# A change to a kernel

A Trainium2 kernel in raw Bass. Each change is traced through the code before it is run; then its result is given, and at the end why.

## The inputs

The reference program's inputs, by name, type and shape:

~~~text
x: float32 [32, 64, 256]
ctx_512: float32 [32, 1601, 64]
L0_xattn_Wq: float32 [256, 256]
L0_xattn_Wkv_expand: float32 [512, 64]
L0_xattn_Wout: float32 [256, 256]
L0_attn_Wq: float32 [256, 2048]
L0_attn_Wk: float32 [256, 512]
L0_attn_Wv: float32 [256, 512]
L0_attn_Wo: float32 [2048, 256]
L0_ffn_norm_w: float32 [256]
L0_ffn_w_gv: float32 [2048, 256]
L0_ffn_w_out: float32 [256, 1024]
~~~

## The kernel

This version passes the check below. Parts that the changes do not touch are left out, as marked.

~~~python
from contextlib import ExitStack
import numpy as np
import concourse.bass as bass
from concourse import mybir
F32 = mybir.dt.float32
F32R = mybir.dt.float32r
BF16 = mybir.dt.bfloat16
ALU = mybir.AluOpType
ACT = mybir.ActivationFunctionType
AX = mybir.AxisListType
ADD_ALL = bass.bass_isa.ReduceOp.add
P = 128
BATCH, SQ, D = 32, 64, 256
L = 64
ROWS = BATCH * SQ
TILES = ROWS // P
CT = 4
CHUNKS = TILES // CT
CR = CT * P
CB = CR // SQ
KD = D // P
XH, XD = 16, 16
OCT = 8
XV = XD + 1
AH, AG, AD = 16, 4, 128
PAIRS = AH // 2
GH = AH // AG
FH = 4 * D
FK = FH // P
HALF = FH // 2
EPS = 1e-5
QB = 127.0
# ... lines 33 to 40 stand in the diff
def build(nc, x, ctxT, x_wqT, x_wkT, x_wvT, x_woutT, a_wq, a_wk, a_wv, a_wo, f_norm, f_wgvT, f_woutT,
          c_ident, c_causal, c_cosq, c_cosk, out):
    es = ExitStack()
    with es:
        def sb(name, shape, dt=F32):
            return es.enter_context(nc.sbuf_tensor(name, shape, dt))
        def sem(name):
            return es.enter_context(nc.semaphore(name))
        xres = sb("xres", [P, TILES, D])
        ident = sb("ident", [P, P])
        ident_bf = sb("ident_bf", [P, P], BF16)
        causal = sb("causal", [P, SQ])
        cosq = sb("cosq", [P, SQ])
# ... lines 54 to 59 left out
        carrier = sb("carrier", [P, 4 + CHUNKS])
# ... lines 61 to 64 left out
        hT_hi = sb("hT_hi", [P, KD, CR], F32R)
        hT_lo = sb("hT_lo", [P, KD, CR], F32R)
        stage = sb("stage", [P, 2, PIECE])
        wq_hi = sb("wq_hi", [P, KD, AH * AD], F32R)
        wq_lo = sb("wq_lo", [P, KD, AH * AD], F32R)
        wkv_hi = sb("wkv_hi", [P, 2, KD, AG * AD], F32R)
        wkv_lo = sb("wkv_lo", [P, 2, KD, AG * AD], F32R)
        wo_hi = sb("wo_hi", [P, AH, D], F32R)
        wo_lo = sb("wo_lo", [P, AH, D], F32R)
# ... lines 74 to 78 left out
        small = sb("small", [P, 8, 16])
# ... lines 80 to 84 left out
        with ExitStack() as p1:
            def sb1(name, shape, dt=F32):
                return p1.enter_context(nc.sbuf_tensor(name, shape, dt))
# ... lines 88 to 99 left out
        with ExitStack() as p2:
            def sb2(name, shape, dt=F32):
                return p2.enter_context(nc.sbuf_tensor(name, shape, dt))
            kT = sb2("kT", [P, AG, CR])
            vpad = sb2("vpad", [P, 2, CT, AG * AD])
            oT_hi = sb2("oT_hi", [P, 2, GH, CR], F32R)
            oT_lo = sb2("oT_lo", [P, 2, GH, CR], F32R)
# ... lines 107 to 109 left out
        with ExitStack() as p3:
            def sb3(name, shape, dt=F32):
                return p3.enter_context(nc.sbuf_tensor(name, shape, dt))
# ... lines 113 to 116 left out
        psum = es.enter_context(nc.psum_tensor("psum", [P, 8, 512], F32))
# ... lines 118 to 124 left out
        s_norm = sem("norm_weights_loaded")
# ... lines 126 to 138 left out
        s_rstd = sem("rstd_ready")
# ... lines 140 to 164 left out
        p2_hn = sem("p2_rows_normalised")
        p2_hT = sem("p2_rows_transposed")
        p2_hi = sem("p2_hT_hi_ready")
        p2_lo = sem("p2_hT_lo_ready")
        p2_k = sem("p2_k_projected")
        p2_v = sem("p2_v_projected")
        p2_ke = sem("p2_k_in_sbuf")
        p2_ve = sem("p2_v_in_sbuf")
        p2_q = sem("p2_q_projected")
        p2_qe = sem("p2_q_in_sbuf")
        p2_sT = sem("p2_scoresT_ready")
        p2_se = sem("p2_scoresT_in_sbuf")
        p2_s = sem("p2_scores_ready")
        p2_mx = sem("p2_max_ready")
        p2_sh = sem("p2_scores_shifted")
        p2_e = sem("p2_exp_ready")
        p2_rs = sem("p2_sum_steps")
        p2_p = sem("p2_probs_ready")
        p2_pT = sem("p2_probs_transposed")
        p2_pe = sem("p2_probsT_in_sbuf")
        p2_o = sem("p2_pv_ready")
        p2_oh = sem("p2_oT_hi_ready")
        p2_ol = sem("p2_oT_lo_ready")
        p2_w = sem("p2_wo_head_done")
        p2_y = sem("p2_yT_ready")
        p2_ye = sem("p2_yT_in_sbuf")
        p2_yt = sem("p2_y_ready")
        p2_x = sem("p2_residual_updated")
# ... lines 193 to 196 left out
        p3_t = sem("p3_rows_rounded")
# ... lines 198 to 210 left out
        qT1 = qT_sb[:, :].rearrange("p (m r) -> p m r", m=KD)
        qT2 = qT_sb[:, :].rearrange("p (e b q) -> p e b q", e=2, b=CB)
        xwq_raw = pT_sb[:, 0, 0:KD * D].rearrange("p (k n) -> p k n", k=KD)
        sT_sb = sc_sb[:, 0, 0:CR]
        s2_sb = sc_sb[:, 0, CR:2 * CR]
        yT_sb = sc_sb[:, 1, :].rearrange("p (c r) -> p c r", c=KD)
        pT2 = pT_sb[:, :, :].rearrange("p g (t n) -> p g t n", t=CT)
        u_sb = hn
        ur_sb = stage[:, 0, :].rearrange("p (i d) -> p i d", i=2)
        ln_sb = stage[:, 1, :].rearrange("p (i d) -> p i d", i=2)
        def bank(i, n=1):
            return psum[:, i:i + n, :].rearrange("p b n -> p (b n)")
        def f32(ap):
# ... lines 224 to 229 stand in the diff
        def has(c, o):
            return not isinstance(c, int) or 0 <= c * CT + o < TILES
        def k_on_p(w):
            return w.rearrange("(k p) n -> p k n", p=P)
        gv_flat = f_wgvT.rearrange("(p k) n -> p (k n)", p=P)
# ... lines 235 to 238 left out
        att_pieces = [cols(wq_d, (wq_hi, wq_lo), k, n) for k in range(KD) for n in range(0, AH * AD, PIECE)]
        att_pieces += [cols(d, (wkv_hi[:, i], wkv_lo[:, i]), k, 0)
                       for i, d in enumerate((wk_d, wv_d)) for k in range(KD)]
# ... lines 242 to 248 left out
        def transpose(dst, src, idn):
            return nc.tensor.matmul(dst, src, idn, start=True, stop=True, is_transpose=True)
        block = es.enter_context(nc.Block())
        @block.sync
        def _(sp):
# ... lines 254 to 263 left out
            for c in range(CHUNKS):
# ... lines 265 to 267 left out
                for h in range(OCT):
                    rows = slice(h * XD, (h + 1) * XD)
# ... lines 270 to 277 left out
            sp.wait_ge(p1_x, TILES)
            sp.dma_start(norm_w[:, :], f_norm.to_broadcast([P, D])).then_inc(s_norm, 16)
            with sp.Fori(0, CHUNKS) as it:
                sp.wait_ge(p3_y, it * CT + CT)
                sp.dma_start(out_d[:, bass.ds(it * CT, CT), :],
                             xres[:, bass.ds(it * CT, CT), :]).then_inc(s_out, 16)
# ... lines 284 to 338 left out
        def _(act):
# ... lines 340 to 350 left out
            def k_front(c):
                act.wait_ge(p1_k, c + 1)
                nc.scalar.copy(kraw[:, :, :], bank(0, 2)).then_inc(p1_ke, 1)
            def h_front(c):
                act.wait_ge(p1_hT, c + 1)
                nc.scalar.copy(hT_hi[:, :, :], bank(2, 2)).then_inc(p1_hi, 1)
            def q_front(c):
                act.wait_ge(p1_q, c + 1)
                nc.scalar.mul(qT_sb[:, :], bank(2, 2), XD ** -0.5).then_inc(p1_qe, 1)
            def phase_1(it, more):
# ... lines 361 to 363 left out
                act.wait_ge(p1_kbd, (it + 1) * KD * OCT * 16)
# ... lines 365 to 372 left out
                def evacuate_probs(j):
                    act.wait_ge(p1_pT, it * CT + j + 1)
                    nc.scalar.copy(pT_sb[:, j % 2, :], bank(4, 2)).then_inc(p1_pe, 1)
                def evacuate_oT(j):
                    act.wait_ge(p1_oT, it * CT + j + 1)
                    nc.scalar.copy(xoT[:, :, :], psum[:, 7, D:2 * D]).then_inc(p1_oe, 1)
# ... lines 379 to 402 left out
            k_front(0)
            h_front(0)
            q_front(0)
            with act.Fori(0, CHUNKS - 1) as it:
                phase_1(it, True)
            phase_1(CHUNKS - 1, False)
            def h_front(c):
                act.wait_ge(p2_hT, c + 1)
                nc.scalar.copy(hT_hi[:, :, :], bank(0, 2)).then_inc(p2_hi, 1)
            def v_front(c, j):
# ... lines 413 to 471 stand in the diff
                def round_rows(o):
                    t = c * CT + o
                    act.wait_ge(p3_f, FACTORS * t + 2)
                    if has(c, o - 2):
                        act.wait_ge(p3_qT, t - 1)
                    nc.scalar.activation(ur_sb[:, o % 2, :], u_sb[:, o % U, :], ACT.Identity,
                                         bias=round_bias[:, 0:1],
                                         scale=rowf[:, (o - AHEAD) % U, INV:INV + 1]).then_inc(p3_t, 1)
# ... lines 480 to 486 left out
                def gate(o, h):
# ... lines 488 to 493 left out
                    nc.scalar.activation(silu[:, h, :], bank(2 * h), ACT.Silu,
                                         scale=rowf[:, (o - AHEAD) % U, WORTH:WORTH + 1]).then_inc(p3_sg, 1)
                def round_hidden(o):
                    t = c * CT + o
                    act.wait_ge(p3_f, FACTORS * (t + AHEAD) + 2)
# ... lines 499 to 528 left out
        def _(dve):
# ... lines 530 to 547 left out
            def chunk_stats(use, first, n):
                for j in range(CT):
                    nc.vector.bn_stats(bn[:, j, :], xres[:, first + j, :]).then_inc(s_stat, 1)
                dve.wait_ge(s_stat, n * 2 * CT + CT)
                nc.vector.memset(carrier[:, 0:1], 0.0)
                for j in range(CT):
                    nc.vector.bn_aggr(mv_c[:, j, :], bn[:, j, :]).then_inc(s_stat, 1)
                dve.wait_ge(s_stat, (n + 1) * 2 * CT)
                last = nc.vector.tensor_scalar(veps[:, use, bass.ds(first, CT)], mv_c[:, :, 1],
                                               1.0, EPS, ALU.mult, ALU.add)
                if use == 2:
                    nc.vector.tensor_scalar(veps[:, 3, bass.ds(first, CT)], mv_c[:, :, 1],
                                            1.0 + EPS, EPS * EPS, ALU.mult, ALU.add)
                nc.vector.tensor_scalar(mv[:, bass.ds(first, CT), :], mv_c[:, :, :],
                                        1.0, None, ALU.mult).then_inc(s_mv, 1)
            def normalise(use, it, done):
                for j in range(CT):
                    nc.vector.tensor_scalar(hn[:, j, :], xres[:, it * CT + j, :],
                                            mv[:, it * CT + j, 0:1], rstd[:, use, bass.ds(it * CT + j, 1)],
                                            ALU.subtract, ALU.mult).then_inc(done, 1)
            def per_head(ap, n):
                return ap.unsqueeze(2).to_broadcast([P, ap.shape[1], n])
            def low_half(hi_ready, lo_ready, banks, c):
                dve.wait_ge(hi_ready, c + 1)
                nc.vector.tensor_tensor(hT_lo[:, :, :].rearrange("p k r -> p (k r)"), bank(banks, 2),
                                        f32(hT_hi[:, :, :]).rearrange("p k r -> p (k r)"),
                                        ALU.subtract).then_inc(lo_ready, 1)
            def v_front(c):
                dve.wait_ge(p1_v, c + 1)
                for e in range(2):
                    rows = slice(e * SQ, (e + 1) * SQ)
                    last = nc.vector.tensor_copy(
                        vbd[rows, :, :, e, 0:XD],
                        psum[rows, 0:2, :].rearrange("p c (b g v) -> p (c b) g v", b=CB // 2, g=OCT))
                last.then_inc(p1_ve, 1)
            def phase_1(it, more):
                def softmax_shift(j):
                    n, i = it * CT + j, j % 2
                    s = sc_sb[:, i, :].rearrange("p (h k) -> p h k", h=XH)
                    ps = bank(2 * i, 2).rearrange("p (h k) -> p h k", h=XH)
# ... lines 588 to 595 left out
                def normalise_o(j):
# ... lines 597 to 601 left out
                    nc.vector.tensor_tensor(on_sb[:, i, :].rearrange("p (h v) -> p h v", h=XH),
                                            o[:, :, 0:XD], per_head(small[:, 2 + i, :], XD),
                                            ALU.mult).then_inc(p1_on, 1)
                def update_residual(j):
                    n = it * CT + j
                    dve.wait_ge(p1_y, n + 1)
                    nc.vector.tensor_tensor(xres[:, n, :], xres[:, n, :], psum[:, 7, 0:D],
                                            ALU.add).then_inc(p1_x, 1)
# ... lines 610 to 618 left out
                if more:
                    dve.wait_ge(s_rstd, 2 * it + 2)
# ... lines 621 to 635 left out
            dve.wait_ge(s_rstd, 1)
# ... lines 637 to 646 left out
            nc.vector.memset(vpad[0:SQ, 1, :, :], 0.0).then_inc(s_set_dve, 1)
            dve.wait_ge(s_tot, 1)
            nc.vector.tensor_reduce(wmean[:, :], wtot[:, :, :], AX.X, ALU.add).then_inc(s_set_dve, 1)
            dve.wait_ge(s_set_dve, 5)
            for i, n in enumerate((2 * FH * D, FH * D)):
                last = nc.vector.tensor_scalar(wscale[:, i:i + 1], wmean[:, i:i + 1], 1.0 / n, 1e-5,
                                               ALU.mult, ALU.max)
            last.then_inc(s_set_dve, 1)
            dve.wait_ge(s_set_dve, 6)
            nc.vector.reciprocal(winv[:, :], wscale[:, :]).then_inc(s_scale, 1)
            def per_batch(cos):
                return cos[:, :].unsqueeze(1).to_broadcast([P, CB, SQ])
# ... lines 659 to 666 stand in the diff
                    dve.wait_ge(s_rstd, c + o // CT + 2 * CHUNKS + 1)
                    if has(c, o - U):
                        dve.wait_ge(p3_t, t - U + 1)
                    nc.vector.tensor_scalar(u_sb[:, o % U, :], xres[:, t, :], mv[:, t, 0:1],
                                            rstd[:, 3, bass.ds(t, 1)], ALU.subtract,
                                            ALU.mult).then_inc(p3_n, 1)
                def rows_max(o):
                    t = c * CT + o
                    dve.wait_ge(p3_u, t + 1)
                    nc.vector.tensor_reduce(rowf[:, (o - AHEAD) % U, STEP:STEP + 1], u_sb[:, o % U, :],
                                            AX.X, ALU.max, apply_absolute_value=True).then_inc(p3_um, 1)
                def hidden(o, h):
# ... lines 679 to 682 left out
                    hs = slice(h * HALF, (h + 1) * HALF)
                    nc.vector.scalar_tensor_tensor(hid[:, o % 2, hs], bank(2 * h + 1),
                                                   rowf[:, (o - AHEAD) % U, WORTH:WORTH + 1],
                                                   silu[:, h, :], ALU.mult, ALU.mult).then_inc(p3_h, 1)
                def hidden_max(o, h):
                    t = c * CT + o
                    dve.wait_ge(p3_h, 2 * t + h + 1)
                    nc.vector.tensor_reduce(rowf[:, o % U, H0_MAX + h:H0_MAX + h + 1],
                                            hid[:, o % 2, h * HALF:(h + 1) * HALF],
                                            AX.X, ALU.max, apply_absolute_value=True).then_inc(p3_hm, 1)
                def finish(o):
# ... lines 694 to 696 left out
                    nc.vector.scalar_tensor_tensor(xres[:, t, :], psum[:, 7, 0:D],
                                                   rowf[:, o % U, WORTH + 1:WORTH + 2],
                                                   xres[:, t, :], ALU.mult, ALU.add).then_inc(p3_y, 1)
                for j in part:
                    n, f = c * CT + j, rowf[:, j % U, :]
                    rows, hid_rows = has(c, j + AHEAD), has(c, j)
# ... lines 703 to 719 left out
                    if not (rows or hid_rows):
                        continue
                    a, b = (0 if rows else 1), (2 if hid_rows else 1)
                    if rows:
                        dve.wait_ge(p3_um, n + AHEAD + 1)
                    if hid_rows:
                        dve.wait_ge(p3_mm, n + 1)
                    nc.vector.tensor_scalar(f[:, STEP + a:STEP + b], f[:, STEP + a:STEP + b], 1e-5, 1.0 / QB,
                                            ALU.max, ALU.mult).then_inc(p3_f, 1)
                    dve.wait_ge(p3_f, FACTORS * (n + AHEAD) + 1)
# ... lines 730 to 812 stand in the diff
            phase_3(CHUNKS - 1, steps(CHUNKS - 1))
        @block.tensor
        def _(pe):
            def three_passes(dst, w_hi, w_lo, m_hi, m_lo, k, nk=KD):
                nc.tensor.matmul(dst, w_hi, m_hi, start=k == 0, stop=False)
                nc.tensor.matmul(dst, w_lo, m_hi, start=False, stop=False)
                return nc.tensor.matmul(dst, w_hi, m_lo, start=False, stop=k == nk - 1)
            def transpose_rows(c, banks, normalised, done):
                for j in range(CT):
                    pe.wait_ge(normalised, c * CT + j + 1)
                    for k in range(KD):
                        last = transpose(psum[:, banks + k, j * P:(j + 1) * P], hn[:, j, k * P:(k + 1) * P],
                                         ident[:, :])
                last.then_inc(done, 1)
# ... lines 827 to 830 left out
            def k_front(c):
                pe.wait_ge(s_ctx, c * 16 + 16)
                for m in range(KD):
                    last = nc.tensor.matmul(bank(m), xwk[:, m * P:(m + 1) * P], ctx_c[:, :],
                                            start=True, stop=True)
                last.then_inc(p1_k, 1)
            def v_front(c):
                pe.wait_ge(p1_ke, c + 1)
                w_par = xwv[:, :].rearrange("p (g e v) -> p e g v", e=2, v=XD)
                for b in range(CB):
                    for e in range(2):
                        last = nc.tensor.matmul(
                            psum[e * SQ:(e + 1) * SQ, b // 4, (b % 4) * P:(b % 4 + 1) * P],
                            ctx_c[:, b * SQ:(b + 1) * SQ], w_par[:, e, :, :], start=True, stop=True,
                            skip_group_check=True)
                last.then_inc(p1_v, 1)
            def q_front(c):
                pe.wait_ge(p1_lo, c + 1)
                for m in range(KD):
                    ms = slice(m * P, (m + 1) * P)
# ... lines 851 to 854 left out
            def phase_1(it, more):
                def scores(j):
                    if j == 0:
                        pe.wait_ge(p1_qe, it + 1)
                        pe.wait_ge(p1_kbd, (it + 1) * KD * OCT * 16)
# ... lines 860 to 862 left out
                    for m in range(KD):
                        for e in range(2):
                            b = 2 * j + e
                            last = nc.tensor.matmul(
                                psum[e * SQ:(e + 1) * SQ, 2 * (j % 2) + m, :], qT1[:, m, b * SQ:(b + 1) * SQ],
                                kbd[:, m, b, :, :].rearrange("p h k -> p (h k)"), start=True, stop=True,
                                skip_group_check=True)
                    last.then_inc(p1_s, 1)
                def transpose_probs(j):
                    pe.wait_ge(p1_p, it * CT + j + 1)
                    if j >= 1:
                        pe.wait_ge(p1_pe, it * CT + j)
                    for g in range(OCT):
                        last = transpose(psum[:, 4 + g // 4, (g % 4) * P:(g % 4 + 1) * P],
                                         sc_sb[:, j % 2, g * P:(g + 1) * P], ident[:, :])
                    last.then_inc(p1_pT, 1)
                def attend(j):
                    pe.wait_ge(p1_pe, it * CT + j + 1)
                    for g in range(OCT):
                        for e in range(2):
                            b = 2 * j + e
                            last = nc.tensor.matmul(
                                psum[e * SQ:(e + 1) * SQ, 6, g * 2 * XV:(g + 1) * 2 * XV],
                                pT_sb[:, j % 2, g * P + e * SQ:g * P + (e + 1) * SQ],
                                vbd[:, b, g, :, :].rearrange("p e v -> p (e v)"), start=True, stop=True,
                                skip_group_check=True)
                    last.then_inc(p1_o, 1)
# ... lines 890 to 927 left out
                attend(3)
                project(2)
                if more:
# ... lines 931 to 933 left out
            k_front(0)
            transpose_rows(0, 2, p1_hn, p1_hT)
            v_front(0)
            q_front(0)
            with pe.Fori(0, CHUNKS - 1) as it:
# ... lines 939 to 1098 stand in the diff
                    t = c * CT + o
                    pe.wait_ge(p3_t, t + 1)
                    if has(c, o - 1):
                        pe.wait_ge(p3_qe, t)
                    for k in range(KD):
                        last = transpose(psum[:, 6, k * P:(k + 1) * P],
                                         ur_sb[:, o % 2, k * P:(k + 1) * P], ident[:, :])
                    last.then_inc(p3_qT, 1)
                def gate_value(o, h):
                    t = c * CT + o
                    if h == 0:
                        pe.wait_ge(p3_qe, t + 1)
                    if has(c, o - 1):
                        pe.wait_ge(p3_h, 2 * t + h - 1)
                    elif h == 1:
                        pe.wait_ge(p2_x, TILES)
                    for b, c0 in ((2 * h, FH), (2 * h + 1, 0)):
                        c0 += h * HALF
                        for k in range(KD):
                            last = nc.tensor.matmul(bank(b), uT_sb[:, o % 2, k * P:(k + 1) * P],
                                                    wgv[:, k, c0:c0 + HALF],
                                                    start=k == 0, stop=k == KD - 1)
                    last.then_inc(p3_gv, 1)
                def transpose_hidden(o):
                    t = c * CT + o
                    pe.wait_ge(p3_t2, t + 1)
                    if has(c, o - 1):
                        pe.wait_ge(p3_he, t)
                    for k in range(FK):
                        last = transpose(psum[:, 4 + k // 4, (k % 4) * P:(k % 4 + 1) * P],
                                         hidr[:, o % 2, k * P:(k + 1) * P], ident[:, :])
                    last.then_inc(p3_hT, 1)
                def down(o):
                    t = c * CT + o
                    pe.wait_ge(p3_he, t + 1)
                    if has(c, o - 1):
                        pe.wait_ge(p3_y, t)
                    for k in range(FK):
                        last = nc.tensor.matmul(psum[:, 7, 0:D], hidT[:, o % 2, k * P:(k + 1) * P],
# ... lines 1138 to 1190 left out
~~~

## The check

Each version is built for the chip and then run in the instruction-level simulator with its race detector on. The run must end, and the outputs must be finite and agree with the reference within bounds. A version can fail by a data race, a semaphore race, a deadlock, NaN or inf, wrong values, a read of memory that it has not written, or a refusal by the build. The simulator fills memory that was never written with NaN and refuses most reads of bytes that still belong to an earlier tile.

## Change 1, to the kernel above

~~~diff
--- before.py
+++ after.py
@@ -33,8 +33,6 @@
 H0_MAX, H1_MAX, STEP, INV, WORTH = 0, 1, 2, 4, 6
 ROUND = 1.5 * 2.0 ** 23
 PIECE = 512
-K_BANK = (0, 1, 3, 0)
-V_BANK = (1, 3, 0, 1)
 U = 4
 AHEAD = 3
 FACTORS = 3
@@ -224,6 +222,16 @@
             return ap.bitcast(F32)
         x_d = x.rearrange("(t p) c -> p t c", p=P)
         out_d = out.rearrange("(t p) c -> p t c", p=P)
+        def attended(c, i, first):
+            if i < 2:
+                return [] if first else [(c - 1, AG - 1, 2 * (i % 2) + k) for k in range(2)]
+            return [(c, i // 2 - 1, 2 * (i % 2) + k) for k in range(2)]
+        def projected(c, i, first):
+            if i < 4 and first:
+                return [], []
+            b, g = (c - 1, AG - 2 + i // 2) if i < 4 else (c, i // 2 - 2)
+            h = GH * g + 2 * (i % 2)
+            return ([(b, h), (b, h + 1)], []) if i == 3 else ([(b, h)], [(b, h + 1)])
         def steps(c):
             peeled = isinstance(c, int)
             return range(-AHEAD - 1 if peeled and c == 0 else 0, CT + 2 if peeled and c == CHUNKS - 1 else CT)
@@ -413,59 +421,44 @@
                 act.wait_ge(p2_v, c * CT + j + 1)
                 for e in range(2):
                     rows = slice(e * SQ, (e + 1) * SQ)
-                    last = nc.scalar.copy(vpad[rows, e, j, :], psum[rows, V_BANK[j], :])
+                    last = nc.scalar.copy(vpad[rows, e, j, :], psum[rows, j % 2, :])
                 last.then_inc(p2_ve, 1)
-            def phase_2(it, more):
-                def softmax_and_probs(s):
-                    act.wait_ge(p2_sh, it * PAIRS + s + 1)
+            def evacuate_o(c, g, t):
+                act.wait_ge(p2_o, (c * AG + g) * CT + t + 1)
+                nc.scalar.copy(oT_hi[:, g % 2, :, t * P:(t + 1) * P].rearrange("p h (b q) -> p h b q", b=2),
+                               bank(4 + t % 2).rearrange("p (b h q) -> p h b q", b=2, h=GH)
+                               ).then_inc(p2_oh, 1)
+            def evacuate_yT(c):
+                act.wait_ge(p2_y, c + 1)
+                nc.scalar.copy(yT_sb[:, :, :], bank(6, 2)).then_inc(p2_ye, 1)
+            def phase_2(c, first, more):
+                for i in range(PAIRS):
+                    act.wait_ge(p2_sT, c * PAIRS + i + 1)
+                    nc.scalar.copy(sT_sb, bank(2)).then_inc(p2_se, 1)
+                    act.wait_ge(p2_sh, c * PAIRS + i + 1)
                     nc.scalar.activation(s2_sb, s2_sb, ACT.Exp).then_inc(p2_e, 1)
-                def evacuate_probs(s):
-                    act.wait_ge(p2_pT, it * PAIRS + s + 1)
-                    g, e = s // 2, s % 2
-                    nc.scalar.copy(pT2[:, g % 2, :, e * P:(e + 1) * P],
+                    if i == 3 and not first:
+                        evacuate_yT(c - 1)
+                    for b, g, t in attended(c, i, first):
+                        evacuate_o(b, g, t)
+                    act.wait_ge(p2_pT, c * PAIRS + i + 1)
+                    nc.scalar.copy(pT2[:, i // 2 % 2, :, (i % 2) * P:(i % 2 + 1) * P],
                                    bank(2).rearrange("p (t n) -> p t n", t=CT)).then_inc(p2_pe, 1)
-                def evacuate_o(g, t):
-                    act.wait_ge(p2_o, (it * AG + g) * CT + t + 1)
-                    nc.scalar.copy(oT_hi[:, g % 2, :, t * P:(t + 1) * P].rearrange("p h (b q) -> p h b q", b=2),
-                                   bank(4 + t % 2).rearrange("p (b h q) -> p h b q", b=2, h=GH)
-                                   ).then_inc(p2_oh, 1)
-                def evacuate_scores(s):
-                    act.wait_ge(p2_sT, it * PAIRS + s + 1)
-                    nc.scalar.copy(sT_sb, bank(2)).then_inc(p2_se, 1)
-                for s in range(PAIRS):
-                    g = s // 2 - 1
-                    if s >= 1:
-                        softmax_and_probs(s - 1)
-                    if s % 2 == 1 and g >= 0:
-                        evacuate_o(g, 2)
-                        evacuate_o(g, 3)
-                    if s >= 1:
-                        evacuate_probs(s - 1)
-                    evacuate_scores(s)
-                    if s % 2 == 0 and g >= 0:
-                        evacuate_o(g, 0)
-                        evacuate_o(g, 1)
-                softmax_and_probs(PAIRS - 1)
-                if more:
-                    h_front(it + 1)
-                evacuate_probs(PAIRS - 1)
-                for t in range(CT):
-                    evacuate_o(AG - 1, t)
-                if more:
-                    v_front(it + 1, 0)
-                    v_front(it + 1, 1)
-                act.wait_ge(p2_y, it + 1)
-                nc.scalar.copy(yT_sb[:, :, :], bank(6, 2)).then_inc(p2_ye, 1)
-                if more:
-                    v_front(it + 1, 2)
-                    v_front(it + 1, 3)
+                    if i < 2:
+                        v_front(c, 2 * i)
+                        v_front(c, 2 * i + 1)
+                    if i == PAIRS - 2 and more:
+                        h_front(c + 1)
             act.wait_ge(p1_x, TILES)
             h_front(0)
+            phase_2(0, True, True)
+            with act.Fori(1, CHUNKS - 1) as it:
+                phase_2(it, False, True)
+            phase_2(CHUNKS - 1, False, False)
             for j in range(CT):
-                v_front(0, j)
-            with act.Fori(0, CHUNKS - 1) as it:
-                phase_2(it, True)
-            phase_2(CHUNKS - 1, False)
+                evacuate_o(CHUNKS - 1, AG - 1, j)
+            evacuate_yT(CHUNKS - 1)
+            nc.scalar.preload_act_table(ACT.Silu)
             nc.scalar.preload_act_table(ACT.Silu)
             act.wait_ge(s_pieceused, N_ATT + N_MLP)
             def phase_3(c):
@@ -659,8 +652,71 @@
             def k_front(c, g):
                 dve.wait_ge(p2_k, c * AG + g + 1)
                 nc.vector.tensor_tensor(kT[:, g, :].rearrange("p (b k) -> p b k", b=CB),
-                                        bank(K_BANK[g]).rearrange("p (b k) -> p b k", b=CB),
+                                        bank(g % 2).rearrange("p (b k) -> p b k", b=CB),
                                         per_batch(cosk), ALU.mult).then_inc(p2_ke, 1)
+            def evacuate_q(c, h):
+                dve.wait_ge(p2_q, c * AH + h + 1)
+                nc.vector.tensor_tensor(qT2[:, h % 2, :, :],
+                                        bank(h % 2).rearrange("p (b k) -> p b k", b=CB),
+                                        per_batch(cosq), ALU.mult).then_inc(p2_qe, 1)
+            def o_low(c, g, t):
+                dve.wait_ge(p2_oh, (c * AG + g) * CT + t + 1)
+                def rows(ap):
+                    return ap[:, g % 2, :, t * P:(t + 1) * P].rearrange("p h (b q) -> p h b q", b=2)
+                nc.vector.tensor_tensor(rows(oT_lo),
+                                        bank(4 + t % 2).rearrange("p (b h q) -> p h b q", b=2, h=GH),
+                                        f32(rows(oT_hi)), ALU.subtract).then_inc(p2_ol, 1)
+            def update_residual(c):
+                dve.wait_ge(p2_yt, c + 1)
+                for j in range(CT):
+                    n = c * CT + j
+                    nc.vector.tensor_tensor(xres[:, n, :], xres[:, n, :],
+                                            psum[:, 6 + j // 2, (j % 2) * D:(j % 2 + 1) * D],
+                                            ALU.add).then_inc(p2_x, 1)
+                dve.wait_ge(p2_x, c * CT + CT)
+                nc.vector.memset(carrier[:, 2:3], 0.0)
+                chunk_stats(2, c * CT, c + 2 * CHUNKS)
+            def phase_2(c, first, more):
+                s = s2_sb.rearrange("p (b k) -> p b k", b=CB)
+                ps = bank(3).rearrange("p (b k) -> p b k", b=CB)
+                for i in range(PAIRS):
+                    n = c * PAIRS + i
+                    dve.wait_ge(p2_s, n + 1)
+                    nc.vector.tensor_reduce(small[:, 4, 0:CB], ps, AX.X, ALU.max).then_inc(p2_mx, 1)
+                    dve.wait_ge(p2_mx, n + 1)
+                    nc.vector.tensor_tensor(s, ps, per_head(small[:, 4, 0:CB], SQ),
+                                            ALU.subtract).then_inc(p2_sh, 1)
+                    if i < PAIRS - 1:
+                        evacuate_q(c, 2 * i + 2)
+                    elif more:
+                        k_front(c + 1, 0)
+                    dve.wait_ge(p2_e, n + 1)
+                    nc.vector.tensor_reduce(small[:, 5, 0:CB], s, AX.X, ALU.add).then_inc(p2_rs, 1)
+                    dve.wait_ge(p2_rs, 2 * n + 1)
+                    nc.vector.reciprocal(small[:, 6, 0:CB], small[:, 5, 0:CB]).then_inc(p2_rs, 1)
+                    dve.wait_ge(p2_rs, 2 * n + 2)
+                    nc.vector.tensor_tensor(s, s, per_head(small[:, 6, 0:CB], SQ),
+                                            ALU.mult).then_inc(p2_p, 1)
+                    weighted = attended(c, i, first)
+                    for b, g, t in weighted[:1]:
+                        o_low(b, g, t)
+                    if i < PAIRS - 1:
+                        evacuate_q(c, 2 * i + 3)
+                    elif more:
+                        k_front(c + 1, 1)
+                    for b, g, t in weighted[1:]:
+                        o_low(b, g, t)
+                    if i == 3 and not first:
+                        update_residual(c - 1)
+                    if more and i == PAIRS - 3:
+                        normalise(1, c + 1, p2_hn)
+                    if more and i == PAIRS - 2:
+                        low_half(p2_hi, p2_lo, 0, c + 1)
+                    if more and i == PAIRS - 1:
+                        k_front(c + 1, 2)
+                        k_front(c + 1, 3)
+                        evacuate_q(c + 1, 0)
+                        evacuate_q(c + 1, 1)
             def phase_3(c, part):
                 def centre_rows(o):
                     t = c * CT + o
@@ -730,83 +786,22 @@
                     nc.vector.reciprocal(f[:, INV + a:INV + b], f[:, STEP + a:STEP + b]).then_inc(p3_f, 1)
                     nc.vector.tensor_tensor(f[:, WORTH + a:WORTH + b], f[:, STEP + a:STEP + b],
                                             wscale[:, a:b], ALU.mult).then_inc(p3_f, 1)
-            def phase_2(it, more):
-                s = s2_sb.rearrange("p (b k) -> p b k", b=CB)
-                def softmax(i):
-                    n = it * PAIRS + i
-                    dve.wait_ge(p2_s, n + 1)
-                    ps = bank(3).rearrange("p (b k) -> p b k", b=CB)
-                    nc.vector.tensor_reduce(small[:, 4, 0:CB], ps, AX.X, ALU.max).then_inc(p2_mx, 1)
-                    dve.wait_ge(p2_mx, n + 1)
-                    nc.vector.tensor_tensor(s, ps, per_head(small[:, 4, 0:CB], SQ),
-                                            ALU.subtract).then_inc(p2_sh, 1)
-                    dve.wait_ge(p2_e, n + 1)
-                    nc.vector.tensor_reduce(small[:, 5, 0:CB], s, AX.X, ALU.add).then_inc(p2_rs, 1)
-                    dve.wait_ge(p2_rs, 2 * n + 1)
-                    nc.vector.reciprocal(small[:, 6, 0:CB], small[:, 5, 0:CB]).then_inc(p2_rs, 1)
-                    dve.wait_ge(p2_rs, 2 * n + 2)
-                    nc.vector.tensor_tensor(s, s, per_head(small[:, 6, 0:CB], SQ),
-                                            ALU.mult).then_inc(p2_p, 1)
-                def evacuate_q(h):
-                    dve.wait_ge(p2_q, it * AH + h + 1)
-                    nc.vector.tensor_tensor(qT2[:, h % 2, :, :],
-                                            bank(h % 2).rearrange("p (b k) -> p b k", b=CB),
-                                            per_batch(cosq), ALU.mult).then_inc(p2_qe, 1)
-                def o_low(g, t):
-                    dve.wait_ge(p2_oh, (it * AG + g) * CT + t + 1)
-                    def rows(ap):
-                        return ap[:, g % 2, :, t * P:(t + 1) * P].rearrange("p h (b q) -> p h b q", b=2)
-                    nc.vector.tensor_tensor(rows(oT_lo),
-                                            bank(4 + t % 2).rearrange("p (b h q) -> p h b q", b=2, h=GH),
-                                            f32(rows(oT_hi)), ALU.subtract).then_inc(p2_ol, 1)
-                for i in range(PAIRS):
-                    g = i // 2 - 1
-                    if i >= 1:
-                        softmax(i - 1)
-                    evacuate_q(2 * i)
-                    if i % 2 == 1 and g >= 0:
-                        o_low(g, 2)
-                        o_low(g, 3)
-                    evacuate_q(2 * i + 1)
-                    if i % 2 == 0 and g >= 0:
-                        o_low(g, 0)
-                        o_low(g, 1)
-                    if more and i == PAIRS - 2:
-                        dve.wait_ge(s_rstd, 2 * CHUNKS)
-                        normalise(1, it + 1, p2_hn)
-                softmax(PAIRS - 1)
-                if more:
-                    low_half(p2_hi, p2_lo, 0, it + 1)
-                    k_front(it + 1, 0)
-                    k_front(it + 1, 1)
-                o_low(AG - 1, 0)
-                o_low(AG - 1, 1)
-                if more:
-                    k_front(it + 1, 2)
-                o_low(AG - 1, 2)
-                o_low(AG - 1, 3)
-                if more:
-                    k_front(it + 1, 3)
-                if not more:
-                    dve.wait_ge(s_norm, 16)
-                    phase_3(0, range(-AHEAD - 1, 0))
-                dve.wait_ge(p2_yt, it + 1)
-                for j in range(CT):
-                    n = it * CT + j
-                    nc.vector.tensor_tensor(xres[:, n, :], xres[:, n, :],
-                                            psum[:, 2 + j // 2, (j % 2) * D:(j % 2 + 1) * D],
-                                            ALU.add).then_inc(p2_x, 1)
-                dve.wait_ge(p2_x, it * CT + CT)
-                nc.vector.memset(carrier[:, 2:3], 0.0)
-                chunk_stats(2, it * CT, it + 2 * CHUNKS)
             dve.wait_ge(s_rstd, 2 * CHUNKS)
             normalise(1, 0, p2_hn)
             low_half(p2_hi, p2_lo, 0, 0)
             for g in range(AG):
                 k_front(0, g)
-            with dve.Fori(0, CHUNKS - 1) as it:
-                phase_2(it, True)
-            phase_2(CHUNKS - 1, False)
+            evacuate_q(0, 0)
+            evacuate_q(0, 1)
+            phase_2(0, True, True)
+            with dve.Fori(1, CHUNKS - 1) as it:
+                phase_2(it, False, True)
+            phase_2(CHUNKS - 1, False, False)
+            for j in range(CT):
+                o_low(CHUNKS - 1, AG - 1, j)
+            dve.wait_ge(s_norm, 16)
+            phase_3(0, range(-AHEAD - 1, 0))
+            update_residual(CHUNKS - 1)
             phase_3(0, range(0, CT))
             with dve.Fori(1, CHUNKS - 1) as it:
                 phase_3(it, steps(it))
@@ -939,160 +934,141 @@
                 phase_1(it, True)
             phase_1(CHUNKS - 1, False)
             def k_front(c, g):
+                if g >= 2:
+                    pe.wait_ge(p2_ke, c * AG + g - 1)
+                else:
+                    pe.wait_ge(p2_lo, c + 1)
                 gs = slice(g * AD, (g + 1) * AD)
                 for k in range(KD):
-                    last = three_passes(bank(K_BANK[g]), wkv_hi[:, 0, k, gs], wkv_lo[:, 0, k, gs],
+                    last = three_passes(bank(g % 2), wkv_hi[:, 0, k, gs], wkv_lo[:, 0, k, gs],
                                         hT_hi[:, k, :], hT_lo[:, k, :], k)
                 last.then_inc(p2_k, 1)
             def v_front(c, j):
+                pe.wait_ge(p2_qe, c * AH + j + 3)
                 rs = slice(j * P, (j + 1) * P)
                 for k in range(KD):
-                    last = three_passes(bank(V_BANK[j]), hT_hi[:, k, rs], hT_lo[:, k, rs],
+                    last = three_passes(bank(j % 2), hT_hi[:, k, rs], hT_lo[:, k, rs],
                                         wkv_hi[:, 1, k, :], wkv_lo[:, 1, k, :], k)
                 last.then_inc(p2_v, 1)
-            def phase_2(it, more):
-                def project_q(h):
-                    if h == 0:
-                        pe.wait_ge(p2_ve, it * CT + CT)
-                    elif h >= 2:
-                        pe.wait_ge(p2_qe, it * AH + h - 1)
-                    hs = slice(h * AD, (h + 1) * AD)
-                    for k in range(KD):
-                        last = three_passes(bank(h % 2), wq_hi[:, k, hs], wq_lo[:, k, hs],
-                                            hT_hi[:, k, :], hT_lo[:, k, :], k)
-                    last.then_inc(p2_q, 1)
-                def scoresT(i):
-                    pe.wait_ge(p2_qe, it * AH + 2 * i + 2)
-                    if i == 0:
-                        pe.wait_ge(p2_ke, it * AG + AG)
-                    else:
-                        pe.wait_ge(p2_pe, it * PAIRS + i)
+            def project_q(c, h):
+                if h < 2:
+                    pe.wait_ge(p2_ke, c * AG + h + 3)
+                elif 4 <= h < 8:
+                    pe.wait_ge(p2_ve, c * CT + h - 3)
+                else:
+                    pe.wait_ge(p2_qe, c * AH + h - 1)
+                hs = slice(h * AD, (h + 1) * AD)
+                for k in range(KD):
+                    last = three_passes(bank(h % 2), wq_hi[:, k, hs], wq_lo[:, k, hs],
+                                        hT_hi[:, k, :], hT_lo[:, k, :], k)
+                last.then_inc(p2_q, 1)
+            def attend(c, g, t):
+                pe.wait_ge(p2_pe, c * PAIRS + 2 * g + 2)
+                if g == 0 and t == 0:
+                    pe.wait_ge(p2_ve, c * CT + CT)
+                if t >= 2 or g >= 1:
+                    pe.wait_ge(p2_ol, (c * AG + g) * CT + t - 1)
+                for e in range(2):
+                    last = nc.tensor.matmul(psum[:, 4 + t % 2, e * 2 * P:(e + 1) * 2 * P],
+                                            vpad[:, e, t, g * AD:(g + 1) * AD], pT2[:, g % 2, t, :],
+                                            start=True, stop=True, skip_group_check=True)
+                last.then_inc(p2_o, 1)
+            def project_o(c, h):
+                g = h // GH
+                pe.wait_ge(p2_ol, (c * AG + g) * CT + CT)
+                for m in range(KD):
+                    ms = slice(m * P, (m + 1) * P)
+                    last = three_passes(bank(6 + m), wo_hi[:, h, ms], wo_lo[:, h, ms],
+                                        oT_hi[:, g % 2, h % GH, :], oT_lo[:, g % 2, h % GH, :], h, AH)
+                if h == AH - 1:
+                    last.then_inc(p2_y, 1)
+            def transpose_y(c):
+                pe.wait_ge(p2_ye, c + 1)
+                for j in range(CT):
+                    for m in range(KD):
+                        last = transpose(psum[:, 6 + j // 2, (j % 2) * D + m * P:(j % 2) * D + (m + 1) * P],
+                                         yT_sb[:, m, j * P:(j + 1) * P], ident[:, :])
+                last.then_inc(p2_yt, 1)
+            def phase_2(c, first, more):
+                for i in range(PAIRS):
+                    n = c * PAIRS + i
+                    early, late = projected(c, i, first)
+                    pe.wait_ge(p2_qe, c * AH + 2 * i + 2)
+                    if not (first and i == 0):
+                        pe.wait_ge(p2_pe, n)
                     for b in range(CB):
                         last = nc.tensor.matmul(
                             psum[(b % 2) * SQ:(b % 2 + 1) * SQ, 2, (b // 2) * P:(b // 2 + 1) * P],
                             kT[:, i // 2, b * SQ:(b + 1) * SQ], qT2[:, :, b, :], start=True, stop=True,
                             skip_group_check=True)
                     last.then_inc(p2_sT, 1)
-                def transpose_scores(i):
-                    pe.wait_ge(p2_se, it * PAIRS + i + 1)
+                    if i == 4 and not first:
+                        pe.wait_ge(p2_x, c * CT)
+                    for b, h in early:
+                        project_o(b, h)
+                    fill = not early
+                    if fill:
+                        project_q(c, 2 * i + 2)
+                    pe.wait_ge(p2_se, n + 1)
                     for j in range(CT):
                         last = transpose(psum[:, 3, j * P:(j + 1) * P], sT_sb[:, j * P:(j + 1) * P],
                                          ident[:, :])
                     last.then_inc(p2_s, 1)
-                def transpose_probs(i):
-                    pe.wait_ge(p2_p, it * PAIRS + i + 1)
+                    if i == PAIRS - 1 and more:
+                        k_front(c + 1, 0)
+                    elif i < PAIRS - 1 and not fill:
+                        project_q(c, 2 * i + 2)
+                    for b, g, t in attended(c, i, first):
+                        attend(b, g, t)
+                    if i == PAIRS - 1 and more:
+                        k_front(c + 1, 1)
+                    elif i < PAIRS - 1:
+                        project_q(c, 2 * i + 3)
+                    if i < 2 and first:
+                        v_front(c, 2 * i)
+                        v_front(c, 2 * i + 1)
+                    pe.wait_ge(p2_p, n + 1)
                     for j in range(CT):
                         last = transpose(psum[:, 2, j * P:(j + 1) * P], s2_sb[:, j * P:(j + 1) * P],
                                          ident[:, :])
                     last.then_inc(p2_pT, 1)
-                def attend(g, t):
-                    pe.wait_ge(p2_pe, it * PAIRS + 2 * g + 2)
-                    if t >= 2 or g >= 1:
-                        pe.wait_ge(p2_ol, (it * AG + g) * CT + t - 1)
-                    for e in range(2):
-                        last = nc.tensor.matmul(psum[:, 4 + t % 2, e * 2 * P:(e + 1) * 2 * P],
-                                                vpad[:, e, t, g * AD:(g + 1) * AD], pT2[:, g % 2, t, :],
-                                                start=True, stop=True, skip_group_check=True)
-                    last.then_inc(p2_o, 1)
-                def project_o(h):
-                    g = h // GH
-                    pe.wait_ge(p2_ol, (it * AG + g) * CT + CT)
-                    for c in range(KD):
-                        cs = slice(c * P, (c + 1) * P)
-                        last = three_passes(bank(6 + c), wo_hi[:, h, cs], wo_lo[:, h, cs],
-                                            oT_hi[:, g % 2, h % GH, :], oT_lo[:, g % 2, h % GH, :], h, AH)
-                    return last
-                for i in range(PAIRS):
-                    g = i // 2 - 1
-                    project_q(2 * i)
-                    if i % 2 == 1 and g >= 0:
-                        attend(g, 2)
-                        attend(g, 3)
-                    project_q(2 * i + 1)
-                    if i % 2 == 0 and g >= 1:
-                        project_o(GH * (g - 1) + 2)
-                    if i >= 1:
-                        transpose_probs(i - 1)
-                    if i % 2 == 0:
-                        if g >= 1:
-                            project_o(GH * (g - 1) + 3)
-                        scoresT(i)
-                        if g >= 0:
-                            attend(g, 0)
-                            attend(g, 1)
-                        transpose_scores(i)
-                    else:
-                        if g >= 0:
-                            project_o(GH * g)
-                        scoresT(i)
-                        if g >= 0:
-                            project_o(GH * g + 1)
-                        transpose_scores(i)
-                g = AG - 1
-                if more:
-                    pe.wait_ge(p2_qe, it * AH + AH)
-                    transpose_rows(it + 1, 0, p2_hn, p2_hT)
-                project_o(GH * (g - 1) + 2)
-                transpose_probs(PAIRS - 1)
-                project_o(GH * (g - 1) + 3)
-                if more:
-                    pe.wait_ge(p2_lo, it + 2)
-                    k_front(it + 1, 0)
-                    k_front(it + 1, 1)
-                attend(g, 0)
-                attend(g, 1)
-                if more:
-                    k_front(it + 1, 2)
-                attend(g, 2)
-                attend(g, 3)
-                if more:
-                    pe.wait_ge(p2_ke, (it + 1) * AG + 1)
-                    k_front(it + 1, 3)
-                project_o(GH * g)
-                if more:
-                    pe.wait_ge(p2_ke, (it + 1) * AG + 2)
-                    v_front(it + 1, 0)
-                project_o(GH * g + 1)
-                if more:
-                    pe.wait_ge(p2_ke, (it + 1) * AG + 3)
-                    v_front(it + 1, 1)
-                project_o(GH * g + 2)
-                last = project_o(GH * g + 3)
-                last.then_inc(p2_y, 1)
-                if more:
-                    pe.wait_ge(p2_ke, (it + 1) * AG + 4)
-                    v_front(it + 1, 2)
-                    pe.wait_ge(p2_ve, (it + 1) * CT + 1)
-                    v_front(it + 1, 3)
-                pe.wait_ge(p2_ye, it + 1)
-                if more:
-                    pe.wait_ge(p2_ve, (it + 1) * CT + 2)
-                for j in range(CT):
-                    for c in range(KD):
-                        last = transpose(psum[:, 2 + j // 2, (j % 2) * D + c * P:(j % 2) * D + (c + 1) * P],
-                                         yT_sb[:, c, j * P:(j + 1) * P], ident[:, :])
-                last.then_inc(p2_yt, 1)
+                    if i < 2 and not first:
+                        v_front(c, 2 * i)
+                        v_front(c, 2 * i + 1)
+                    if i == 3 and not first:
+                        transpose_y(c - 1)
+                    if i == PAIRS - 2 and more:
+                        pe.wait_ge(p2_qe, c * AH + AH)
+                        transpose_rows(c + 1, 0, p2_hn, p2_hT)
+                    if i == PAIRS - 1 and more:
+                        k_front(c + 1, 2)
+                        k_front(c + 1, 3)
+                        project_q(c + 1, 0)
+                        project_q(c + 1, 1)
+                    for b, h in late:
+                        project_o(b, h)
             pe.wait_ge(s_pieceused, N_ATT)
             pe.wait_ge(s_set_dve, 4)
             pe.wait_ge(p1_x, TILES)
             transpose_rows(0, 0, p2_hn, p2_hT)
-            pe.wait_ge(p2_lo, 1)
-            k_front(0, 0)
-            k_front(0, 1)
-            k_front(0, 2)
-            pe.wait_ge(p2_ke, 1)
-            k_front(0, 3)
-            pe.wait_ge(p2_ke, 2)
-            v_front(0, 0)
-            pe.wait_ge(p2_ke, 3)
-            v_front(0, 1)
-            pe.wait_ge(p2_ke, 4)
-            v_front(0, 2)
-            pe.wait_ge(p2_ve, 1)
-            v_front(0, 3)
-            with pe.Fori(0, CHUNKS - 1) as it:
-                phase_2(it, True)
-            phase_2(CHUNKS - 1, False)
+            for g in range(AG):
+                k_front(0, g)
+            project_q(0, 0)
+            project_q(0, 1)
+            phase_2(0, True, True)
+            with pe.Fori(1, CHUNKS - 1) as it:
+                phase_2(it, False, True)
+            phase_2(CHUNKS - 1, False, False)
+            c, g, h = CHUNKS - 1, AG - 1, GH * (AG - 2)
+            project_o(c, h)
+            attend(c, g, 0)
+            attend(c, g, 1)
+            project_o(c, h + 1)
+            attend(c, g, 2)
+            attend(c, g, 3)
+            for h in range(h + 2, AH):
+                project_o(c, h)
+            transpose_y(c)
             pe.wait_ge(s_pieceused, N_ATT + N_MLP)
             def phase_3(c):
                 def transpose_rounded_rows(o):
~~~

### Trace

1. The hunks, in order.
 - Constants: `K_BANK` and `V_BANK` go.
 - Helpers: `attended` and `projected` give the (chunk, group/head) work for pair i.
 - Scalar queue: V from bank j%2. `phase_2(c, first, more)` is reordered, with sT, s2, pT2, vpad, oT_hi, yT_sb and hT_hi. Epilogue and a second Silu preload.
 - Vector queue: K from bank g%2, q, o_low, residual from banks 6-7 (was 2-3), new `phase_2`, epilogue.
 - Tensor queue: K, V and q share banks 0-1; sT and pT use bank 2, scores bank 3, attend banks 4-5, output projection and y transposes banks 6-7. Epilogue before phase 3.

2. Banks 0 and 1 across K, q, V. CHUNKS is 4, PAIRS 8, AH 16.
 - K0 and K1 wait `p2_lo`; K2 and K3 wait `p2_ke, c * AG + g - 1`, values 1 and 2. q0 and q1 wait `p2_ke` 3 and 4. q2 and q3 wait `p2_qe` 1 and 2.
 - V0 and V1 wait `c * AH + j + 3`, values 3 and 4, so q2 and q3 are out. q4 to q7 wait `p2_ve` 1 to 4. V2 and V3 wait `p2_qe` 5 and 6. q8 waits 7.
 - The next chunk's row transposes wait `p2_qe, c * AH + AH`, and the next K0 waits for both readers of those transposes through `p2_lo`. Each bank is emptied before reuse.

3. Is kT read early, now that the scoresT wait on `p2_ke` is gone? `project_q(c, 1)` waits `p2_ke, c * AG + 4`, all four groups, earlier on the same queue. Rewriting kT[3] for c+1 at i=7 follows `p2_s, n + 1`, posted after the last scoresT. This closes.

4. Banks 2 and 3, s2 and qT2. scoresT(i) waits `p2_pe, n`, so probabilities i-1 have left bank 2. Bank 3 is rewritten after the PE waited `p2_p` of pair i-1, which follows the vector reads. The vector shift into s2 waits `p2_s, n + 1`, posted after the PE transposed pair i-1 out of s2; matmuls complete in program order, by the Trainium skill's TensorE page. `evacuate_q(c, 2i+2)` overwrites qT2 after the same wait. No gap here.

5. vpad, oT and pT2 at a middle trip, c=1.
 - i=0 attends (0,3,0..1), i=1 attends (0,3,2..3). V0 and V1 are multiplied at the end of i=0, V2 and V3 at the end of i=1, so each vpad slice is replaced after its last reader.
 - `attend(1,0,0)` does not wait `p2_ol` for bank 4. Is (0,3,2) still being read there? At i=2 the PE first runs `project_o(0, 12)`, which waits `p2_ol` (0*4+3)*4+4 = 16, all of chunk 0. Closed.
 - oT slot 0: heads 0-3 are used at i=4 and 5; group 2 is attended from i=6. Slot 1: heads 4-7 at i=6 and 7; group 3 at i=0 of the next chunk. Both safe.
 - pT2 slot 0 is refilled at i=4 after group 0 is attended at i=2 and 3.

6. Cycle test, i=0 to 3. At c=0, i=0 the PE waits `p2_qe` 4 for V1 before `p2_p`; the vector queue needs only `p2_e` and q3, already issued by the PE. At i=3 with c>=1, heads 14 and 15 come before the scores; scalar evacuates yT after the exponential, the PE transposes y at the end, and the vector adds it last in that pair. At i=6 the PE waits for `p2_qe` 16, given inside i=6, then transposes rows normalised at i=5; scalar's `h_front` and vector's `low_half` follow. No cycle appears.

7. Banks 6 and 7 in the chunk loop. Heads 8-15 of c-1 fall in i=0..3, y is transposed into these banks at the end of i=3, and at i=4 `pe.wait_ge(p2_x, c * CT)` holds head 0 of c until the four residual adds of c-1. For c=1 that is 4, for c=3 it is 12. Guarded. Chunk 3 has no following i=4, so its handover to phase 3 needs its own step.

8. Epilogue, chunk 3. The PE issues heads 8, attend, 9, attend, 10-15, then `transpose_y(3)`, which writes banks 6 and 7 and posts `p2_yt` 4. After that comes `pe.wait_ge(s_pieceused, N_ATT + N_MLP)` and phase 3. The vector queue's order is:
 `phase_3(0, range(-AHEAD - 1, 0))`
 `update_residual(CHUNKS - 1)`
 The residual reads `psum[:, 6 + j // 2, ...]`, so j=0 and 1 read all of bank 6.

9. What does the PE write first to bank 6 in phase 3? `transpose_rounded_rows(0)` writes `psum[:, 6, k * P:(k + 1) * P]`, columns 0-255, which are exactly tile 12's y. Its waits are `pe.wait_ge(p3_t, t + 1)`, value 1, and, only if a previous row exists, `p3_qe`. Nothing there names `p2_x`.

10. Does `p3_t` 1 imply the residual adds? `round_rows(0)` on the scalar queue waits `p3_f, FACTORS * t + 2`, value 2 for row 0. Those increments come from the vector steps with `has(c, j + AHEAD)`: j = -3 gives row 0, and its three factor instructions post `p3_f` to 3. Step j = -3 lies in `range(-4, 0)`, wholly before `update_residual(3)` in the vector program. Thus `p3_t` 1 can arrive before the residual reads bank 6.

11. Does another wait cover it? `gate_value` has `pe.wait_ge(p2_x, TILES)`, but only for h == 1 of row 0. Gate (0,0) first needs `p3_qe` 1, which comes from evacuating the row transpose, so that wait lies after the write. It protected gate banks 2 and 3, where y used to stand. `p2_ye` covers only scalar's read of yT from banks 6-7, not the vector's later read of y. The `s_pieceused` increments are left out; a separate `p2_x` wait at the gate would be needless if they carried that order. Lines 1138 onward are also left out; the printed waits give no order.

12. Consequence. The PE write of bank 6 and the vector reads of `update_residual(3)` overlap in bytes, bank and quadrants. By the Trainium skill's PSUM page, TensorE writing and VectorE reading one bank × quadrant at once is a collision with no hardware arbitration. If the PE wins, tile 12 also receives rounded-row data. Bank 7 meets `down` later, after the gate's `p2_x` wait.

13. Remaining places. The doubled `preload_act_table(ACT.Silu)` repeats a load and writes no tensor. `normalise(1, c + 1)` without its old `s_rstd` wait is covered by `dve.wait_ge(s_rstd, 2 * CHUNKS)` before the phase. chunk_stats of c-1 touches only that chunk's mv.

14. Weighing. The steady state holds. The certain gap is the last y in bank 6 against the first phase-3 row transpose: the wait that guarded the old location comes one step too late for the new one. Wrong values would follow from the same fault, but the detector should name the unordered pair first. The forecast is a data race.

Verdict before the run: it fails with a data race (chance of passing: 6 in 100).

### Result

The version failed with a data race.

~~~text
PsumBankConflict: PSUM bank conflict (core 0): PE WRITE(psum) and the earlier DVE READ(psum) both use PSUM bank 6, partitions 0-31, and nothing orders them: the earlier instruction is DVE instruction #631 and engine PE is only synchronized with DVE instructions through #618.
Prior Instruction I-2563 : DVE TensorTensor out=[dt.float32@xres_set+3328:[[4096, 128], [1, 256]]] in=[dt.float32@xres_set+3328:[[4096, 128], [1, 256]], dt.float32@psum_set+3328:[[4096, 128], [1, 256]]] op=AluOpType.add  update:S[p2_residual_updated]++1
Current Instruction I-5210 :  PE Matmult wait:S[p3_rows_rounded]>=1 out=[dt.float32@psum_set+3072:[[4096, 128], [1, 128]]] in=[dt.float32@ident_set:[[128, 128], [1, 128]], dt.float32@stage_set:[[1024, 128], [1, 128]]] start_tensor_calc=True stop_tensor_calc=True is_transpose=True tile_size=(128, 128) tile_position=(0, 0) 
~~~

## Trying a fix

Steps 8 to 10 already found this fault: the earlier party is DVE #631, a p2_residual_updated add; PE, at p3_rows_rounded >= 1, knows DVE only through #618. A repair must put the four adds before that handover. Moving the residual first does so without adding a PE wait that left-out vector steps might turn into a cycle.

~~~diff
--- before.py
+++ after.py
@@ -801,6 +801,6 @@
                 o_low(CHUNKS - 1, AG - 1, j)
             dve.wait_ge(s_norm, 16)
+            update_residual(CHUNKS - 1)
             phase_3(0, range(-AHEAD - 1, 0))
-            update_residual(CHUNKS - 1)
             phase_3(0, range(0, CT))
             with dve.Fori(1, CHUNKS - 1) as it:
~~~

With the adds first in the vector queue, `p3_f` 2, then `p3_t` 1, carry them to the PE before it writes bank 6; bank 7 follows too. The residual needs `p2_yt` 4, reached through `p2_ol`, `p2_y` and `p2_ye`, none of which needs phase 3, so no cycle should form. Counts stay equal. The cost is lost overlap of the row preparation with the last projections. A second fault in left-out lines remains the main risk. Chance of passing: 84 in 100.

The patched version passed the check.

The run confirms that placing the four adds first orders the reported pair; the patched version was not run on a chip. The order is real, but wider than needed: row preparation no longer overlaps the last projections. "A repair must put the four adds before that handover" is false: a PE wait on `p2_x` before the transpose also orders them. Whether the program would then end rests on left-out vector lines; the feared cycle was a guess at them. `gate_value`'s `pe.wait_ge(p2_x, TILES)` is now redundant.

## Why change 1 failed

No two engines may meet unordered on one PSUM bank × quadrant, whether or not their bytes overlap. The rule is in the message and on the Trainium skill's PSUM page, which reports an error and wrong data when the accesses meet; nothing in the failing version keeps them apart on a chip (not run there).

In the first kernel y stood in banks 2-3, whose first phase-3 writer, gate h == 1, waited `p2_x, TILES`.

The trace in hindsight. Steps 9 and 10 decided it.

Step 12, "the vector reads of `update_residual(3)` overlap in bytes", is false as stated: only tile 12's read shares bytes. Tile 13 shares only the bank and partitions, and is the pair reported; tiles 14 and 15 read bank 7.

Step 13, "touches only that chunk's mv", is false: `chunk_stats` also writes `bn`, `mv_c`, `veps[:, 2]`, `veps[:, 3]` and `carrier`.

Step 11 left the `s_pieceused` increments open; the result settles that they do not order this pair.

To carry over. When a change moves a buffer to other PSUM banks, find the first later access to the new banks by another engine and check that a wait, or a chain of waits through other semaphores, orders it after the last use of the buffer; a wait placed for the old banks may come too late.
